# A change to a kernel

A Trainium2 kernel in Tile for eight cores. Each change is traced through the code before it is run; then its result is given, and at the end why.

## The inputs

From the reference program:

~~~python
kernel_name = 'mk_xattn_ffn_d1_seqx_r4_4ab581'
~~~

The reference program's inputs, by name, type and shape, before any split over the cores:

~~~text
x: bfloat16 [64, 128, 256]
ctx_1024: bfloat16 [64, 128, 256]
L0_xattn_Wq: bfloat16 [256, 256]
L0_xattn_bq: bfloat16 [256]
L0_xattn_Wk: bfloat16 [256, 256]
L0_xattn_bk: bfloat16 [256]
L0_xattn_Wv: bfloat16 [256, 256]
L0_xattn_bv: bfloat16 [256]
L0_ffn_Wg: bfloat16 [16, 256]
L0_ffn_W1: bfloat16 [16, 256, 256]
L0_ffn_b1: bfloat16 [16, 256]
L0_ffn_W2: bfloat16 [16, 256, 256]
L0_ffn_b2: bfloat16 [16, 256]
L0_ffn_W3: bfloat16 [16, 256, 256]
L0_ffn_b3: bfloat16 [16, 256]
~~~

## The kernel

This version passes the check below.

~~~python
import contextlib
from concourse import bass, mybir
import concourse.dve_ops as dve_ops
from concourse.masks import make_identity, make_upper_triangular
bf16 = mybir.dt.bfloat16
f16 = mybir.dt.float16
f32 = mybir.dt.float32
i32 = mybir.dt.int32
i16 = mybir.dt.int16
u16 = mybir.dt.uint16
AF = mybir.ActivationFunctionType
OP = mybir.AluOpType
AX = mybir.AxisListType
ET = mybir.EngineType
CORES = ("core_a", "core_b", "hbm")
GROUP = [list(range(8))]
NC4 = 4
NT = 512
NHI = 144
SLOTS = NHI * 16
IDXW = 180
GW = 516
CW = 720
def input_shard_spec():
    return {
        "x": (CORES, None, None),
        "ctx_1024": (CORES, None, None),
        "L0_ffn_W1": (CORES, None, None),
        "L0_ffn_W2": (CORES, None, None),
        "L0_ffn_W3": (CORES, None, None),
    }
def bc(ap, n):
    return ap.to_broadcast(list(ap.shape[:-1]) + [n])
def kernel(tc, ins, outs):
    nc = tc.nc
    x, ctx = ins["x"], ins["ctx_1024"]
    out = outs[0]
    V, S, G, P = nc.vector, nc.scalar, nc.gpsimd, nc.tensor
    with contextlib.ExitStack() as es:
        sb = es.enter_context(tc.sbuf_pool(name="sb", bufs=1))
        wk = es.enter_context(tc.sbuf_pool(name="wk", bufs=2))
        es1 = es.enter_context(contextlib.ExitStack())
        sa = es1.enter_context(tc.sbuf_pool(name="sa", bufs=1))
        wa = es1.enter_context(tc.sbuf_pool(name="wa", bufs=2))
        pm = es.enter_context(tc.psum_pool(name="pm", bufs=1))
        xs = sa.tile([128, 8, 256], bf16, name="xs")
        cs = sa.tile([128, 8, 256], bf16, name="cs")
        wraw = sa.tile([128, 2, 3, 2, 256], bf16, name="wraw")
        wqkv = sa.tile([128, 3, 2, 256], bf16, name="wqkv")
        wq, wkk, wv = wqkv[:, 0], wqkv[:, 1], wqkv[:, 2]
        br = sb.tile([128, 128], bf16, name="br")
        b3z = sb.tile([128, 256], bf16, name="b3z")
        b2z = sb.tile([64, 4, 256], bf16, name="b2z")
        bvb = sa.tile([128, 256], bf16, name="bvb")
        ones = sb.tile([128, 128], f16, name="ones")
        V.memset(br[:], 0.0)
        V.memset(b3z[:], 0.0)
        V.memset(b2z[:], 0.0)
        V.memset(ones[:], 1.0)
        def ld(eng, dst, src, a, n):
            eng.dma_start(out=dst[:, a:a + n, :], in_=src[a:a + n, :, :].rearrange("c p d -> p c d"))
        def ldw(eng, i, n):
            eng.dma_start(out=wqkv[:, i], in_=ins["L0_xattn_" + n][:, :].rearrange("(d p) f -> p d f", p=128))
        idf = sb.tile([128, 128], f32, name="idf")
        idb = sb.tile([128, 128], bf16, name="idb")
        idh = sb.tile([128, 128], f16, name="idh")
        make_identity(nc, idf[:])
        G.tensor_copy(out=idb[:], in_=idf[:])
        ld(nc.sync, xs, x, 0, 4)
        ld(nc.scalar, cs, ctx, 0, 4)
        ldw(nc.scalar, 2, "Wv")
        ldw(nc.sync, 1, "Wk")
        ldw(nc.sync, 0, "Wq")
        for k, n in enumerate(("W1", "W3", "W2")):
            for e in range(2):
                nc.sync.dma_start(out=wraw[:, e, k, :, :], in_=ins["L0_ffn_" + n][e, :, :].rearrange("(m p) d -> p m d", p=128))
            if k == 0:
                ld(nc.sync, cs, ctx, 4, 4)
                ld(nc.sync, xs, x, 4, 4)
        warm = sb.tile([128, 1], f32, name="warm")
        S.activation(warm[:], ones[:, 0:1], AF.Exp)
        G.dma_start(out=br[96:98, :], in_=ins["L0_xattn_bq"][:].rearrange("(m p) -> m p", p=128))
        G.dma_start(out=br[98:100, :], in_=ins["L0_xattn_bk"][:].rearrange("(m p) -> m p", p=128))
        G.dma_start(out=br[0:32, :], in_=ins["L0_ffn_b1"][:, :].rearrange("e (m p) -> (e m) p", p=128))
        G.dma_start(out=br[64:96, :], in_=ins["L0_ffn_Wg"][:, :].rearrange("e (m p) -> (e m) p", p=128))
        G.tensor_copy(out=idh[:], in_=idf[:])
        G.dma_start(out=bvb[:], in_=ins["L0_xattn_bv"][:].rearrange("(o f) -> o f", o=1).to_broadcast([128, 256]))
        G.dma_start(out=b3z[0:16, :], in_=ins["L0_ffn_b3"][:, :])
        for c in range(4):
            G.dma_start(out=b2z[16 * c:16 * c + 16, c, :], in_=ins["L0_ffn_b2"][:, :])
        it = sb.tile([128, 128], i32, name="it")
        G.iota(it[:], pattern=[[1, 128]], base=128, channel_multiplier=-1)
        it8 = sb.tile([128, 8], i32, name="it8")
        itt = sb.tile([128, 8], i32, name="itt")
        G.iota(it8[:], pattern=[[1, 8]], base=0, channel_multiplier=0)
        G.iota(itt[:], pattern=[[0, 8]], base=0, channel_multiplier=1)
        ith = sb.tile([128, NHI], i32, name="ith")
        G.iota(ith[:], pattern=[[1, NHI]], base=0, channel_multiplier=0)
        itk = sb.tile([128, 16], i32, name="itk")
        G.iota(itk[:], pattern=[[128, 4], [0, 4]], base=0, channel_multiplier=1)
        ut = sb.tile([128, 128], f16, name="ut")
        make_upper_triangular(nc, ut[:], val=1.0, diag=False)
        gpad = sb.tile([128, 4, 8], f32, name="gpad")
        G.memset(gpad[:], -1e30)
        offs = [sb.tile([128, 17], f32, name=f"off{h}") for h in range(2)]
        idxs = [sb.tile([128, IDXW], u16, name=f"idx{h}") for h in range(2)]
        idxc = [sb.tile([128, 144], u16, name=f"idxc{h}") for h in range(2)]
        for h in range(2):
            G.memset(offs[h][:], 0.0)
            G.memset(idxs[h][:], 0)
            G.memset(idxc[h][:], 0)
        ihi = sb.tile([128, NHI, 16], f16, name="ihi")
        G.tensor_copy(out=ihi[:], in_=ith[:].rearrange("p (f o) -> p f o", o=1).to_broadcast([128, NHI, 16]))
        Yts = [sb.tile([128, SLOTS + NT, 2], bf16, name=f"Yt{h}") for h in range(2)]
        selrep = sb.tile([128, 128], f32, name="selrep")
        rep16 = sb.tile([16, 128], f16, name="rep16")
        bm = sb.tile([128, 8], f32, name="bm")
        tok16 = sb.tile([128, 16], f16, name="tok16")
        wall = [sb.tile([128, 8, 3, 2, 256], bf16, name=f"wall{j}") for j in range(2)]
        wt = [sb.tile([128, 3, 2, 256], bf16, name=f"wt{j}") for j in range(2)]
        bcol = sb.tile([128, 128], f32, name="bcol")
        wgT = sb.tile([128, 2, 16], bf16, name="wgT")
        x1 = sb.tile([128, 8, 256], f32, name="x1")
        XT = [sb.tile([128, NT, 2], bf16, name=f"XT{h}") for h in range(2)]
        scs = [sb.tile([128, 4, 16], f32, name=f"sc{h}") for h in range(2)]
        wsl = [sb.tile([128, SLOTS + NT], f16, name=f"wsl{h}") for h in range(2)]
        xT = sa.tile([128, 2, 1024], f16, name="xT")
        cT = sa.tile([128, 2, 1024], bf16, name="cT")
        qT = sa.tile([128, 2, 1024], f16, name="qT")
        kT = sa.tile([128, 2, 1024], f16, name="kT")
        Vv = sa.tile([128, 8, 256], f16, name="Vv")
        fin = sb.tile([128, 2, NC4 * 256], bf16, name="fin")
        R = {}
        def pr_(dt, shape):
            return pm.tile(shape, dt, name="r", bufs=2)
        def p1_(dt, shape):
            return pm.tile(shape, dt, name="p1", bufs=2)
        def p3_(dt, shape):
            return pm.tile(shape, dt, name="p3", bufs=2)
        def py_(dt, shape):
            return pm.tile(shape, dt, name="py")
        def run(*gens):
            live = list(gens)
            while live:
                for g in list(live):
                    try:
                        next(g)
                    except StopIteration:
                        live.remove(g)
        def gap(n):
            for _ in range(n):
                yield
        def lock(*gens):
            live = list(gens)
            while live:
                for g in list(live):
                    if next(g, 1) == 1:
                        live.remove(g)
                yield
        def step(g, n):
            for _ in range(n):
                if next(g, 1) == 1:
                    return False
            return True
        def chain(*gs):
            for g in gs:
                yield from g
        def consts():
            V.tensor_scalar(it[:], it[:], 15, None, OP.bitwise_and)
            V.tensor_scalar(itt[:], itt[:], 4, None, OP.logical_shift_right)
            V.tensor_scalar(selrep[:], it[:], 0, None, OP.is_equal)
            V.tensor_tensor(bm[:], itt[:], it8[:], OP.is_equal)
            V.tensor_copy(out=tok16[:], in_=itk[:])
            V.tensor_copy(out=rep16[:], in_=selrep[0:16, :])
        def bias_cols():
            tp = pr_(bf16, [128, 128])
            P.transpose(tp[:], br[:], idb[:])
            S.copy(bcol[:, 0:96], tp[:, 0:96])
            S.copy(bcol[:, 98:100], tp[:, 98:100])
            S.activation(bcol[:, 96:98], tp[:, 96:98], AF.Identity, scale=1.0 / 16)
            S.copy(wgT[:], tp[:, 64:96].rearrange("p (e m) -> p m e", m=2))
        def weights(j):
            tw = py_(bf16, [128, 3, 2, 2, 128])
            for k in range(3):
                for m in range(2):
                    for d in range(2):
                        P.transpose(tw[:, k, d, m, :], wraw[:, j, k, m, d * 128:(d + 1) * 128], idb[:])
            S.copy(wt[j][:].rearrange("p k d i -> p (k d i)"), tw[:].rearrange("p k d m q -> p (k d m q)"))
            o = wall[j][:].rearrange("p r k d i -> p r (k d i)")
            with tc.collective(replica_groups=GROUP, shared_outs=[o], sems=1) as cc:
                (recv,) = cc.sems
                cc.remote_dma_broadcast_einops(o, wt[j][:].rearrange("p k d i -> p (k d i)"), remote_sem=recv, repeat="R p f -> S p R f")
                cc.wait_inc(recv, 16, acquire=[o])
        def layernorm2(src, dst):
            st = wk.tile([128, 2, 6], f32, name="st")
            mv = wk.tile([128, 2, 2], f32, name="mv")
            rst = wk.tile([128, 2], f32, name="rs")
            ve = wk.tile([128, 2], f32, name="ve")
            si = wk.tile([128, 2], i32, name="si")
            hv = wk.tile([128, 2], f32, name="hv")
            t = wk.tile([128, 2], f32, name="nt")
            rs = rst[:]
            for c in range(2):
                V.bn_stats(out=st[:, c, :], in_=src(c))
                yield
            for c in range(2):
                V.bn_aggr(out=mv[:, c, :], in_=st[:, c, :])
            yield
            V.tensor_scalar(ve[:], mv[:, :, 1], 1e-5, None, OP.add)
            yield
            V.tensor_scalar(si[:], ve[:].bitcast(i32), 1, None, OP.logical_shift_right)
            V.tensor_scalar(hv[:], ve[:], -0.5, None, OP.mult)
            yield
            V.tensor_scalar(rs.bitcast(i32), si[:], -1.0, float(0x5F3759DF), OP.mult, OP.add)
            yield
            for _ in range(2):
                V.tensor_tensor(t[:], rs, rs, OP.mult)
                yield
                V.tensor_tensor(t[:], t[:], hv[:], OP.mult)
                yield
                V.scalar_tensor_tensor(rs, t[:], 1.5, rs, OP.add, OP.mult)
                yield
            for c in range(2):
                V.tensor_scalar(dst(c), src(c), mv[:, c, 0:1], rst[:, c:c + 1], OP.subtract, OP.mult)
                yield
        def front_kv(g):
            hs = slice(g * 256, (g + 1) * 256)
            ty = p1_(bf16, [128, 2, 256])
            for c in range(2):
                for d in range(2):
                    P.transpose(ty[:, d, c * 128:(c + 1) * 128], cs[:, 2 * g + c, d * 128:(d + 1) * 128], idb[:])
            S.copy(cT[:, :, hs], ty[:])
            yield
            pv = p1_(f32, [128, 2, 256])
            for c2 in range(2):
                c = 2 * g + c2
                for d in range(2):
                    P.matmul(pv[:, c2, :], cT[:, d, c * 128:(c + 1) * 128], wv[:, d, :], start=d == 0, stop=d == 1)
            S.copy(Vv[:, 2 * g:2 * g + 2, :], pv[:])
            yield
            if g == 0:
                bias_cols()
            if g == 1:
                kq = [pr_(f32, [128, 2, 256]) for _ in range(2)]
            elif g == 3:
                kq = py_(f32, [128, 2, 2, 256])
                kq = [kq[:, i] for i in range(2)]
            else:
                kq = [p3_(f32, [128, 2, 256]) for _ in range(2)]
            R["kq", g] = kq
            for f in range(2):
                for d in range(2):
                    P.matmul(kq[0][:, f, :], wkk[:, d, f * 128:(f + 1) * 128], cT[:, d, hs], start=d == 0, stop=d == 1)
            for f in range(2):
                S.activation(kT[:, f, hs], kq[0][:, f, :], AF.Identity, bias=bcol[:, 98 + f:99 + f])
            yield
        def front_q(g):
            hs = slice(g * 256, (g + 1) * 256)
            xn = wa.tile([128, 2, 256], f16, name="xn")
            G.tensor_tensor(x1[:, 2 * g:2 * g + 2, :], xs[:, 2 * g:2 * g + 2, :], bvb[:].rearrange("p (o f) -> p o f", o=1).to_broadcast([128, 2, 256]), OP.add)
            yield from layernorm2(lambda c: xs[:, 2 * g + c, :], lambda c: xn[:, c, :])
            tx = p1_(f16, [128, 2, 256])
            for c in range(2):
                for d in range(2):
                    P.transpose(tx[:, d, c * 128:(c + 1) * 128], xn[:, c, d * 128:(d + 1) * 128], idh[:])
            yield
            if g < 2:
                V.tensor_copy(out=xT[:, :, hs], in_=tx[:])
            else:
                S.copy(xT[:, :, hs], tx[:])
            kq = R["kq", g]
            for f in range(2):
                for d in range(2):
                    P.matmul(kq[1][:, f, :], wq[:, d, f * 128:(f + 1) * 128], xT[:, d, hs], start=d == 0, stop=d == 1)
            for f in range(2):
                S.activation(qT[:, f, hs], kq[1][:, f, :], AF.Identity, bias=bcol[:, 96 + f:97 + f], scale=1.0 / 16)
            yield
        def attn_p(g):
            p = p1_(f32, [128, 2, 128])
            for c in range(2):
                cc_ = slice((2 * g + c) * 128, (2 * g + c + 1) * 128)
                for f in range(2):
                    P.matmul(p[:, c, :], qT[:, f, cc_], kT[:, f, cc_], start=f == 0, stop=f == 1)
            yield
            nm = wk.tile([128, 2], f32, name="nm")
            V.tensor_reduce(nm[:], p[:], AX.X, OP.max, negate=True)
            yield
            pe = wa.tile([128, 2, 128], f16, name="pe")
            rsum = wa.tile([128, 2], f32, name="rsum")
            for c in range(2):
                S.activation(pe[:, c, :], p[:, c, :], AF.Exp, bias=nm[:, c:c + 1], scale=1.0, accum_out=rsum[:, c:c + 1])
            R["pe", g] = pe, rsum
            yield
        def attn_o(g):
            h = g // 2
            ps_ = pr_ if g < 2 else p1_
            pe, rsum = R["pe", g]
            pt = ps_(f16, [128, 2, 128])
            for c in range(2):
                P.transpose(pt[:, c, :], pe[:, c, :], idh[:])
            pts = wa.tile([128, 2, 128], f16, name="pts")
            S.copy(pts[:], pt[:])
            rinv = wk.tile([128, 2], f32, name="rinv")
            V.reciprocal(rinv[:], rsum[:])
            yield
            po = ps_(f32, [128, 2, 256])
            for c in range(2):
                P.matmul(po[:, c, :], pts[:, c, :], Vv[:, 2 * g + c, :], start=True, stop=True)
            yield
            for c in range(2):
                V.scalar_tensor_tensor(x1[:, 2 * g + c, :], po[:, c, :], rinv[:, c:c + 1], x1[:, 2 * g + c, :], OP.mult, OP.add)
            yield
        def attn_g(g):
            h = g // 2
            ps_ = pr_
            xn2 = wa.tile([128, 2, 256], f32, name="xn2")
            yield from layernorm2(lambda c: x1[:, 2 * g + c, :], lambda c: xn2[:, c, :])
            yield from gap(1)
            tg = ps_(f32, [128, 2, 256])
            for c in range(2):
                for d in range(2):
                    P.transpose(tg[:, d, c * 128:(c + 1) * 128], xn2[:, c, d * 128:(d + 1) * 128], idf[:])
            yield from gap(4)
            q0 = (g % 2) * 256
            lT = wa.tile([128, 2, 256], bf16, name="lT")
            xh = XT[h][:, q0:q0 + 256, :].rearrange("p n d -> p d n")
            S.copy(xh, tg[:])
            yield from gap(4)
            V.tensor_tensor(lT[:], tg[:], xh, OP.subtract)
            yield from gap(4)
            pg = ps_(f32, [128, 2, 16])
            for c in range(2):
                for i in range(2):
                    for d in range(2):
                        src = XT[h][:, q0 + c * 128:q0 + (c + 1) * 128, d] if i == 0 else lT[:, d, c * 128:(c + 1) * 128]
                        P.matmul(pg[:, c, :], src, wgT[:, d, :], start=i == 0 and d == 0, stop=i == 1 and d == 1)
            yield from gap(3)
            V.tensor_copy(out=scs[h][:, 2 * (g % 2):2 * (g % 2) + 2, :], in_=pg[:])
            yield
        def routing(h):
            sc = scs[h]
            scv = sc[:].rearrange("p c (g e) -> p c g e", g=4)
            V.tensor_reduce(gpad[:, :, 0:4], scv, AX.X, OP.max)
            ex = wk.tile([128, 4, 16], f32, name="ex")
            S.activation(ex[:], sc[:], AF.Tanh, scale=0.5)
            yield
            g8 = wk.tile([128, 4, 8], f32, name="g8")
            for c in range(4):
                V.max(g8[:, c, :], gpad[:, c, :])
            yield
            gm = wk.tile([128, 4, 4, 1], f32, name="gm")
            V.tensor_tensor(gm[:, :, :, 0], gpad[:, :, 0:4], bc(g8[:, :, 1:2], 4), OP.is_lt)
            yield
            ms = wk.tile([128, 4, 16], f32, name="ms")
            V.scalar_tensor_tensor(ms[:].rearrange("p c (g e) -> p c g e", g=4), bc(gm[:], 4), -1e30, scv, OP.mult, OP.add)
            yield
            m8 = wk.tile([128, 4, 8], f32, name="m8")
            for c in range(4):
                V.max(m8[:, c, :], ms[:, c, :])
            yield
            M = wk.tile([128, 4, 16], f16, name="M")
            V.tensor_tensor(M[:], ms[:], bc(m8[:, :, 3:4], 16), OP.is_ge)
            s4 = wk.tile([128, 4, 4], f32, name="s4")
            S.activation(s4[:], m8[:, :, 0:4], AF.Tanh, scale=0.5)
            oh = wk.tile([128, 4, 4, 16], f32, name="oh")
            msb = ms[:].rearrange("p c (o e) -> p c o e", o=1).to_broadcast([128, 4, 4, 16])
            V.tensor_tensor(oh[:], msb, bc(m8[:, :, 0:4].rearrange("p c (k o) -> p c k o", o=1), 16), OP.is_equal)
            yield from gap(2)
            wkt = wk.tile([128, 4, 4], f32, name="wkt")
            ws = wk.tile([128, 4, 1], f32, name="ws")
            rk = pr_(f32, [128, 80])
            rkv = rk[:, 0:64].rearrange("p (c e) -> p c e", e=16)
            for c in range(4):
                P.matmul(rk[:, 64:80], ones[:], M[:, c, :], start=c == 0, stop=c == 3)
            for c in range(4):
                P.matmul(rkv[:, c, :], ut[:], M[:, c, :], start=True, stop=c == 0)
                for c2 in range(c):
                    P.matmul(rkv[:, c, :], ones[:], M[:, c2, :], start=False, stop=c2 == c - 1)
            yield from gap(2)
            V.tensor_scalar(s4[:], s4[:], 0.5, 0.5, OP.mult, OP.add)
            yield
            tot = rk[:, 64:80]
            pad = wk.tile([128, 16], i32, name="pad")
            V.tensor_scalar(pad[:], tot, 15.0, None, OP.add)
            V.tensor_reduce(ws[:, :, 0], s4[:], AX.X, OP.add)
            yield
            V.tensor_scalar(pad[:], pad[:], -16, None, OP.bitwise_and)
            V.tensor_scalar(ws[:], ws[:], 0.4, None, OP.mult)
            yield
            off = offs[h]
            V.tensor_tensor_scan(off[:, 1:17], pad[:], pad[:], 0.0, OP.add, OP.bypass)
            V.reciprocal(ws[:], ws[:])
            yield
            pf = wk.tile([128, 4, 1, 16], f32, name="pf")
            V.tensor_tensor(pf[:, :, 0, :], rkv, off[:, 0:16].rearrange("p (o e) -> p o e", o=1).to_broadcast([128, 4, 16]), OP.add)
            V.tensor_tensor(wkt[:], s4[:], bc(ws[:], 4), OP.mult)
            G.tensor_scalar(ex[:], ex[:], 0.5, 0.5, OP.mult, OP.add)
            G.tensor_tensor(ex[:], ex[:], M[:], OP.mult)
            wb = wk.tile([128, 64], bf16, name="wb")
            G.tensor_tensor(wb[:].rearrange("p (c e) -> p c e", e=16), ex[:], bc(ws[:], 16), OP.mult)
            R[h, "wb"] = wb
            yield
            pr = wk.tile([128, 4, 4, 16], f32, name="pr")
            V.tensor_tensor(pr[:], oh[:], pf[:].to_broadcast([128, 4, 4, 16]), OP.mult)
            yield
            pos = wk.tile([128, 16], f32, name="pos")
            V.tensor_reduce(pos[:].rearrange("p (c k) -> p c k", k=4), pr[:], AX.X, OP.add)
            yield
            hii = wk.tile([128, 1, 16], i16, name="hii")
            V.tensor_scalar(hii[:, 0, :], pos[:], 1.0 / 16, -0.46875, OP.mult, OP.add)
            yield
            lof = wk.tile([128, 1, 16], f16, name="lof")
            V.scalar_tensor_tensor(lof[:, 0, :], hii[:, 0, :], -16.0, pos[:], OP.mult, OP.add)
            yield
            lo1 = wk.tile([128, 16, 16], f16, name="lo1")
            ins = V.tensor_tensor(lo1[:], ihi[:, 0:16, :], lof[:].to_broadcast([128, 16, 16]), OP.is_equal)
            lo1t = wk.tile([128, 16, 16], f16, name="lo1t")
            G.tensor_tensor(lo1t[:], lo1[:], tok16[:].rearrange("p (o q) -> p o q", o=1).to_broadcast([128, 16, 16]), OP.mult)
            lo1w = wk.tile([128, 16, 16], f16, name="lo1w")
            G.tensor_tensor(lo1w[:], lo1[:], wkt[:].rearrange("p (o c) k -> p o (c k)", o=1).to_broadcast([128, 16, 16]), OP.mult)
            hi1 = wk.tile([128, NHI, 16], f16, name="hi1", bufs=1)
            yield from gap(1)
            for q in range(0, 16, 4):
                with tc.issue_after(ins.ins) if h == 0 else contextlib.nullcontext():
                    V.tensor_tensor(hi1[:, :, q:q + 4], ihi[:, :, q:q + 4], hii[:, :, q:q + 4].to_broadcast([128, NHI, 4]), OP.is_equal)
                yield from gap(1)
            yield from gap(4)
            pl = pr_(f32, [16, NHI])
            for q in range(16):
                P.matmul(pl[:], lo1t[:, :, q], hi1[:, :, q], start=q == 0, stop=q == 15)
            tab = sb.tile([1, 64], i32, name=f"tab{h}")
            V.tensor_scalar(tab[:, 0:16], rk[0:1, 64:80], 1.0, None, OP.max)
            V.tensor_copy(out=tab[:, 16:32], in_=off[0:1, 0:16])
            V.tensor_scalar(tab[:, 32:48], off[0:1, 0:16], 1.0 / 16, None, OP.mult)
            R[h, "tab"] = tab
            R.update({(h, "m8"): m8, (h, "s4"): s4, (h, "ex"): ex, (h, "M"): M, (h, "pos"): pos, (h, "ws"): ws})
            yield from gap(6)
            ls = wk.tile([16, NHI], f16, name="ls")
            S.copy(ls[:], pl[:])
            yield from gap(2)
            pi = pr_(f32, [128, NHI])
            P.matmul(pi[:], rep16[:], ls[:], start=True, stop=True)
            yield from gap(2)
            V.tensor_copy(out=idxs[h][:, 0:NHI], in_=pi[:])
            R[h, "idx"] = True
            yield
            plw = pr_(f32, [16, NHI])
            for q in range(16):
                P.matmul(plw[:], lo1w[:, :, q], hi1[:, :, q], start=q == 0, stop=q == 15)
            yield from gap(5)
            lw = wk.tile([16, NHI], f16, name="lw")
            S.copy(lw[:], plw[:])
            yield from gap(2)
            wv_ = wsl[h][:, 0:SLOTS].rearrange("p (f l) -> p l f", l=16)
            for a in range(0, 16, 3):
                n = min(3, 16 - a)
                px = pr_(f32, [128, 3, NHI])
                for i in range(n):
                    P.matmul(px[:, i, :], idh[0:16, a + i:a + i + 1].to_broadcast([16, 128]), lw[:], start=True, stop=True)
                yield from gap(2)
                S.copy(wv_[:, a:a + n, :], px[:, 0:n, :])
                R[h, "wsl"] = a + n == 16
                yield
        def routing_w(h):
            sc = scs[h]
            pos, wb = R[h, "pos"], R[h, "wb"]
            pq = wk.tile([128, 16, 8], f32, name="pq")
            V.tensor_tensor(pq[:], bc(pos[:].rearrange("p (a o) -> p a o", o=1), 8), bm[:].rearrange("p (o b) -> p o b", o=1).to_broadcast([128, 16, 8]), OP.mult)
            yield from gap(3)
            pc = pr_(f32, [128, 128])
            P.matmul(pc[:], selrep[:], pq[:].rearrange("p a b -> p (a b)"), start=True, stop=True)
            yield from gap(3)
            V.tensor_copy(out=idxc[h][:, 0:128], in_=pc[:])
            pw = pr_(bf16, [64, 128])
            P.transpose(pw[:], wb[:], idb[:])
            yield from gap(3)
            wT = sb.tile([64, 128], bf16, name=f"wT{h}")
            S.copy(wT[:], pw[:])
            R[h, "wT"] = wT
            yield
        sems = [tc.alloc_semaphore(f"cs{i}") for i in range(8)]
        nsem = [0]
        def crit(tiles, fn):
            s = sems[nsem[0] % 8]
            nsem[0] += 1
            with tc.tile_critical(done={(s, 1): tiles}):
                fn().then_inc(s, 1)
        K = {}
        def const_regs():
            for n, e in (("P", P), ("S", S), ("V", V)):
                for v in (1, 2):
                    K[n, v] = e.to_reg(v)
            K["V", 512] = V.to_reg(512)
        st = {}
        why = "counts of at most 512 tokens by construction"
        def load(h, engines, lo, key, mn, mx):
            _, v = nc.values_load_multi_w_load_instructions(R[h, "tab"][0:1, lo:lo + 16], engines=engines, min_val=mn, max_val=mx, skip_runtime_bounds_check_because=why)
            for i in range(16):
                st[h, key, i] = v[i]
        def e_gather(h, e):
            if e == 0:
                load(h, [ET.Pool], 32, "oc", 0, NHI)
            xgt = wk.tile([128, GW, 2], bf16, name="xgt", bufs=8)
            G.indirect_copy(xgt[:].bitcast(f32).rearrange("p a o -> p (a o)"), XT[h][:].bitcast(f32).rearrange("p a o -> p (a o)"), idxs[h][:, bass.ds(st[h, "oc", e], 33)], i_know_this_is_slow=True)
            st[h, "xgt", e] = xgt
        def e_load(h):
            load(h, [ET.PE, ET.Activation, ET.DVE], 0, "n", 1, 512)
            load(h, [ET.DVE], 16, "off", 0, SLOTS)
        def e_regs(h, e):
            if e % 2 == 0:
                ns = [st[h, "n", e + i] for i in range(2)]
                b = e % 4
                one, two = K["P", 1], K["P", 2]
                pad3 = [(one, one)] * 3
                pr = [P.shape_register(3 * (b + i) + j) for i in range(2) for j in range(3)]
                sh = [[(s, n)] + pad3 for n in ns for s in (two, one, 0)]
                P.move_shape(pr[0:3], sh[0:3])
                P.move_shape(pr[3:6], sh[3:6])
                one, two = K["S", 1], K["S", 2]
                S.move_shape([S.shape_register(b + i) for i in range(2)], [[(one, n)] + [(one, one)] * 3 for n in ns])
                one, two, big = K["V", 1], K["V", 2], K["V", 512]
                vs = []
                for i in range(2):
                    vs += [[(one, ns[i]), (big, two), (one, one), (one, one)], [(two, ns[i]), (one, two), (one, one), (one, one)]]
                V.move_shape([V.shape_register(4 * b + i) for i in range(4)], vs)
                vs = []
                for n in ns:
                    vs += [[(one, n), (one, one), (one, one), (one, one)], [(one, n), (0, two), (one, one), (one, one)]]
                V.move_shape([V.shape_register(4 * b + i) for i in range(4, 8)], vs)
        def p_regs(e):
            return [P.shape_register(3 * (e % 4) + j) for j in range(3)]
        def v_regs(e):
            b = 4 * (e % 4 - e % 2)
            return [V.shape_register(b + j) for j in (2 * (e % 2), 2 * (e % 2) + 1, 4 + 2 * (e % 2), 5 + 2 * (e % 2))]
        def e_w1(h, e, hook):
            if e and e % 2 == 0 or h and e == 0:
                e_regs(h, e)
            r2, r1, _ = p_regs(e)
            a1 = S.shape_register(e % 4)
            W, r, xgt = wall[e % 2], e // 2, st[h, "xgt", e]
            s1 = wk.tile([128, 2, NT], bf16, name="s1")
            for m in range(2):
                p1 = p1_(f32, [128, 512])
                for d in range(2):
                    P.matmul(p1[:].shape_from_register(r1), W[:, r, 0, d, m * 128:(m + 1) * 128], xgt[:, 0:NT, d].shape_from_register(r2), start=d == 0, stop=d == 1)
                S.activation(s1[:, m, :].shape_from_register(a1), p1[:].shape_from_register(a1), AF.Silu, bias=bcol[:, 2 * e + m:2 * e + m + 1])
                hook()
            st[h, "s1", e] = s1
        def e_w3(h, e, hook):
            r2, r1, r0 = p_regs(e)
            v0 = v_regs(e)[2]
            W, r, xgt, s1 = wall[e % 2], e // 2, st[h, "xgt", e], st[h, "s1", e]
            hh = wk.tile([128, 2, NT], bf16, name="hh")
            for m in range(2):
                p3 = p3_(f32, [128, 512])
                for d in range(2):
                    P.matmul(p3[:].shape_from_register(r1), W[:, r, 1, d, m * 128:(m + 1) * 128], xgt[:, 0:NT, d].shape_from_register(r2), start=d == 0, stop=False)
                P.matmul(p3[:].shape_from_register(r1), b3z[:, m * 128:(m + 1) * 128], idb[:, e:e + 1].to_broadcast([128, NT]).shape_from_register(r0), start=False, stop=True)
                V.custom_op(
                    dve_ops.TENSOR_TENSOR_REDUCE, out=hh[:, m, :].shape_from_register(v0), in0=p3[:].shape_from_register(v0),
                    in1=s1[:, m, :].shape_from_register(v0), s0=0.0, s1=1.0)
                hook()
            st[h, "hh", e] = hh
        def e_w2(h, e):
            r2, r1, _ = p_regs(e)
            v1, v2, _, v3 = v_regs(e)
            W, r, hh, Yt = wall[e % 2], e // 2, st[h, "hh", e], Yts[h]
            py = py_(f32, [128, 2, 512])
            for dd in range(2):
                for m in range(2):
                    P.matmul(py[:, dd, :].shape_from_register(r1), W[:, r, 2, m, dd * 128:(dd + 1) * 128], hh[:, m, :].shape_from_register(r1), start=m == 0, stop=m == 1)
            off = st[h, "off", e]
            crit([py, Yt, wsl[h]], lambda: V.custom_op(
                dve_ops.TENSOR_TENSOR_REDUCE, out=Yt[:, bass.ds(off, NT), :].rearrange("p n m -> p m n").shape_from_register(v2),
                in0=py[:].shape_from_register(v1),
                in1=wsl[h][:, bass.ds(off, NT)].rearrange("p (o n) -> p o n", o=1).to_broadcast([128, 2, NT]).shape_from_register(v3), s0=0.0, s1=1.0))
        COLS = ((0, 45, 720), (45, 64, 1020), (108, 21, 324))
        PARTS = ((0, 1), (1, 3), (3, 4))
        Q = {}
        def c_gather(h, j):
            a, n, w = COLS[j]
            if j == 0:
                Q[h] = wb_.tile([128, 2052, 2], bf16, name="Yg", bufs=1)
            G.indirect_copy(Q[h][:, 16 * a:16 * a + w, :].bitcast(f32).rearrange("p a o -> p (a o)"), Yts[h][:, 0:SLOTS, :].bitcast(f32).rearrange("p a o -> p (a o)"), idxc[h][:, a:a + n], i_know_this_is_slow=True)
        def c_chunk(h, j, c):
            Yg = Q[h]
            pk = pr_(f32, [128, 256])
            for d in range(2):
                P.matmul(pk[:, d * 128:(d + 1) * 128], R[h, "wT"][:], b2z[:, c, d * 128:(d + 1) * 128], start=True, stop=False)
                for k in range(4):
                    a = c * 512 + k * 128
                    P.matmul(pk[:, d * 128:(d + 1) * 128], Yg[:, a:a + 128, d], idb[:], start=False, stop=k == 3)
            yield
            V.tensor_tensor(fin[:, h, c * 256:(c + 1) * 256], pk[:], x1[:, 4 * h + c, :], OP.add)
            yield
        def c_send(h, i, lo_, hi_, both):
            n = hi_ - lo_
            ev = evs[i]
            cc = CC[0]
            cc.remote_dma_broadcast_einops(ev[:], fin[:, h, lo_ * 256:hi_ * 256], remote_sem=cc.sems[i], repeat="R p f -> S p R f")
            cc.wait_inc(cc.sems[i], 16, acquire=[ev[:]])
            for r0 in range(2):
                eng = nc.scalar if r0 and both else nc.sync
                for cq in range(n):
                    b0 = 4 * h + lo_ + cq
                    eng.dma_start(out=out[:, :, :].rearrange("(r b) p d -> b p r d", b=8)[b0][:, 4 * r0:4 * r0 + 4, :], in_=ev[:, 4 * r0:4 * r0 + 4, cq * 256:(cq + 1) * 256])
        def after(g, n):
            for _ in range(n):
                yield
            yield from g
        def call(f, *a):
            f(*a)
            yield
        def memset_y():
            for h in range(2):
                G.memset(Yts[h][:].bitcast(f32), 0.0)
        CC = [None]
        with contextlib.nullcontext():
            run(front_kv(0), front_kv(1), front_q(0), front_q(1))
            const_regs()
            consts()
            run(chain(attn_p(0), attn_o(0)), chain(attn_p(1), attn_o(1)))
            weights(0)
            memset_y()
            run(attn_g(0), attn_g(1))
            weights(1)
            run(routing(0))
            run(front_kv(2), front_kv(3))
            run(chain(front_q(2), attn_p(2), attn_o(2)), chain(front_q(3), attn_p(3), attn_o(3)))
            e_load(0)
            e_regs(0, 0)
            sides = [chain(lock(attn_g(2), attn_g(3)), routing_w(0))]
            step(sides[0], 8)
        with tc.manual_schedule(engines={ET.PE, ET.Activation, ET.DVE, ET.Pool}), contextlib.ExitStack() as es2:
            for e in range(8):
                e_gather(0, e)
            def half0():
                c_gather(0, 0)
                yield from gap(20)
                c_gather(0, 1)
                yield from gap(4)
                yield from c_chunk(0, 0, 0)
                yield from gap(12)
                c_gather(0, 2)
                yield from gap(4)
                yield from c_chunk(0, 1, 1)
                yield from c_chunk(0, 1, 2)
                yield from gap(12)
                yield from c_chunk(0, 2, 3)
                c_send(0, 0, 0, 4, False)
                yield
            def hook():
                for g in list(sides):
                    if not step(g, 1):
                        sides.remove(g)
            def w(f, t, *a):
                f(t // 16, t % 16, *a)
            todo = list(range(8, 32))
            w(e_w1, 0, hook)
            opened = False
            for t in range(32):
                w(e_w3, t, hook)
                if t:
                    while t == 17 and not R.get((1, "wsl")):
                        hook()
                    w(e_w2, t - 1)
                    hook()
                if t == 15:
                    e_load(1)
                if t == 16:
                    sides.append(half0())
                if t < 31:
                    while t + 1 in todo and not (t + 1 < 16 or (1, "idx") in R):
                        hook()
                    while todo and todo[0] <= t + 8 and (todo[0] < 16 or (1, "idx") in R):
                        w(e_gather, todo.pop(0))
                    w(e_w1, t + 1, hook)
                if not opened and not sides:
                    opened = True
                    es1.close()
                    wb_ = es.enter_context(tc.sbuf_pool(name="wb", bufs=1))
                    evs = [wb_.tile([128, 8, n * 256], bf16, name=f"ev{i}") for i, n in enumerate((4, 1, 2, 1))]
                    CC[0] = es2.enter_context(tc.collective(replica_groups=GROUP, shared_outs=[e[:] for e in evs], sems=4))
                    sides.append(chain(routing(1), routing_w(1)))
            w(e_w2, 31)
            while sides:
                hook()
            for j in range(3):
                c_gather(1, j)
            for j in range(3):
                for c in range(*PARTS[j]):
                    for _ in c_chunk(1, j, c):
                        pass
                c_send(1, j + 1, *PARTS[j], True)
~~~

## The check

Each version is built for the chip and then run in the instruction-level simulator with its race detector on. The run must end, and the outputs must be finite and agree with the reference within bounds. A version can fail by a data race, a semaphore race, a deadlock, NaN or inf, wrong values, a read of memory that it has not written, or a refusal by the build. The simulator fills memory that was never written with NaN and refuses most reads of bytes that still belong to an earlier tile. Tile gives a tile its slot at its first write; tiles of one tag take their slots in the order in which the code first writes them, while other ready work may be reordered; a deadlock over slots is found when the kernel is built. The race detector takes semaphore waits and drains, with what follows from them, as order. Queue order serves between TensorE's matmuls and transposes, except in the row-tile case below; on another engine it does not order a compute instruction's write after an earlier compute instruction's read, whatever the distance. It also counts as data races, when nothing orders them, two engines on one PSUM bank and 32-partition quadrant, reads included; two matmuls from different row tiles of one tiling mode into one bank and quadrant; and two Pool instructions in which different Q7 cores both read or both write the same 16 partitions, the cores being counted from each operand's start partition. A wait on an engine's compute instruction covers its earlier compute instructions. Most reads of SBUF or PSUM bytes last written under another tensor's name are refused, padding included.

## Change 1, to the kernel above

~~~diff
--- before.py
+++ after.py
@@ -2,6 +2,7 @@
 from concourse import bass, mybir
 import concourse.dve_ops as dve_ops
 from concourse.masks import make_identity, make_upper_triangular
+from concourse.replica_groups import get_cc_xor_peer_info
 bf16 = mybir.dt.bfloat16
 f16 = mybir.dt.float16
 f32 = mybir.dt.float32
@@ -467,10 +468,15 @@
             pq = wk.tile([128, 16, 8], f32, name="pq")
             V.tensor_tensor(pq[:], bc(pos[:].rearrange("p (a o) -> p a o", o=1), 8), bm[:].rearrange("p (o b) -> p o b", o=1).to_broadcast([128, 16, 8]), OP.mult)
             yield from gap(3)
-            pc = pr_(f32, [128, 128])
-            P.matmul(pc[:], selrep[:], pq[:].rearrange("p a b -> p (a b)"), start=True, stop=True)
+            pc = pr_(f32, [128, 136])
+            P.matmul(pc[:, 0:128], selrep[:], pq[:].rearrange("p a b -> p (a b)"), start=True, stop=True)
+            for i in range(2):
+                P.matmul(pc[0:1, 128 + 4 * i:132 + 4 * i], pos[:, 7 + 8 * i:8 + 8 * i], idf[:, 124:128], start=True, stop=True)
             yield from gap(3)
-            V.tensor_copy(out=idxc[h][:, 0:128], in_=pc[:])
+            V.tensor_copy(out=idxc[h][:, 0:128], in_=pc[:, 0:128])
+            left = sb.tile([1, 8], i32, name=f"left{h}")
+            V.tensor_copy(out=left[:], in_=pc[0:1, 128:136])
+            R[h, "left"] = left
             pw = pr_(bf16, [64, 128])
             P.transpose(pw[:], wb[:], idb[:])
             yield from gap(3)
@@ -574,15 +580,20 @@
                 dve_ops.TENSOR_TENSOR_REDUCE, out=Yt[:, bass.ds(off, NT), :].rearrange("p n m -> p m n").shape_from_register(v2),
                 in0=py[:].shape_from_register(v1),
                 in1=wsl[h][:, bass.ds(off, NT)].rearrange("p (o n) -> p o n", o=1).to_broadcast([128, 2, NT]).shape_from_register(v3), s0=0.0, s1=1.0))
-        COLS = ((0, 45, 720), (45, 64, 1020), (108, 21, 324))
-        PARTS = ((0, 1), (1, 3), (3, 4))
+        PARTS = ((0, 2), (2, 3), (3, 4))
         Q = {}
         def c_gather(h, j):
-            a, n, w = COLS[j]
             if j == 0:
-                Q[h] = wb_.tile([128, 2052, 2], bf16, name="Yg", bufs=1)
-            G.indirect_copy(Q[h][:, 16 * a:16 * a + w, :].bitcast(f32).rearrange("p a o -> p (a o)"), Yts[h][:, 0:SLOTS, :].bitcast(f32).rearrange("p a o -> p (a o)"), idxc[h][:, a:a + n], i_know_this_is_slow=True)
-        def c_chunk(h, j, c):
+                Q[h] = wb_.tile([128, 2048, 2], bf16, name="Yg", bufs=1)
+            a = 1024 * j
+            G.indirect_copy(Q[h][:, a:a + 1020, :].bitcast(f32).rearrange("p a o -> p (a o)"), Yts[h][:, 0:SLOTS, :].bitcast(f32).rearrange("p a o -> p (a o)"), idxc[h][:, 64 * j:64 * j + 64], i_know_this_is_slow=True)
+        def c_left_regs(h):
+            _, v = nc.values_load_multi_w_load_instructions(R[h, "left"][0:1, :], engines=[ET.DVE], min_val=0, max_val=SLOTS - 1, skip_runtime_bounds_check_because=why)
+            st[h, "left"] = v
+        def c_left(h, j):
+            for i in range(4):
+                V.tensor_copy(out=Q[h][:, 1024 * j + 1020 + i, :].bitcast(f32), in_=Yts[h][:, bass.ds(st[h, "left"][4 * j + i], 1), :].rearrange("p o m -> p (o m)").bitcast(f32))
+        def c_chunk(h, c):
             Yg = Q[h]
             pk = pr_(f32, [128, 256])
             for d in range(2):
@@ -593,17 +604,42 @@
             yield
             V.tensor_tensor(fin[:, h, c * 256:(c + 1) * 256], pk[:], x1[:, 4 * h + c, :], OP.add)
             yield
-        def c_send(h, i, lo_, hi_, both):
-            n = hi_ - lo_
+        def c_send(h, i, lo_, hi_):
+            cc, ev = CC[0], evs[i]
+            cc.remote_dma_broadcast_einops(ev[:], fin[:, h, lo_ * 256:hi_ * 256], remote_sem=cc.sems[i], repeat="R p f -> S p R f")
+        def c_wait(i):
+            CC[0].wait_inc(CC[0].sems[i], 16, acquire=[evs[i][:]])
+        def ov(h, lo_, cq):
+            return out[:, :, :].rearrange("(r b) p d -> b p r d", b=8)[4 * h + lo_ + cq]
+        def c_store(h, i, lo_, hi_, engs):
             ev = evs[i]
-            cc = CC[0]
-            cc.remote_dma_broadcast_einops(ev[:], fin[:, h, lo_ * 256:hi_ * 256], remote_sem=cc.sems[i], repeat="R p f -> S p R f")
-            cc.wait_inc(cc.sems[i], 16, acquire=[ev[:]])
-            for r0 in range(2):
-                eng = nc.scalar if r0 and both else nc.sync
-                for cq in range(n):
-                    b0 = 4 * h + lo_ + cq
-                    eng.dma_start(out=out[:, :, :].rearrange("(r b) p d -> b p r d", b=8)[b0][:, 4 * r0:4 * r0 + 4, :], in_=ev[:, 4 * r0:4 * r0 + 4, cq * 256:(cq + 1) * 256])
+            for cq in range(hi_ - lo_):
+                for r0 in range(2):
+                    engs[r0].dma_start(out=ov(h, lo_, cq)[:, 4 * r0:4 * r0 + 4, :], in_=ev[:, 4 * r0:4 * r0 + 4, cq * 256:(cq + 1) * 256])
+        def peer(arm):
+            return get_cc_xor_peer_info(arm.logical % 128, arm.logical % 8)
+        def p_send(h, i):
+            cc, ev, (lo_, hi_) = CC[0], evs[i], PARTS[i - 1]
+            for arm in tc.SwitchCoreId([ET.Pool], n=128):
+                r = arm.logical % 8
+                if r:
+                    to = peer(arm)
+                    cc.remote_dma(ev[:, r, :], fin[:, h, lo_ * 256:hi_ * 256], remote_sem=cc.sems[i], pid=to.peer_pid, routing_id=to.peer_routing_id, dma_engine_mask=to.peer_dma_mask)
+        def p_recv(h, *pieces):
+            for arm in tc.SwitchCoreId([ET.Pool, ET.SP, ET.Activation], n=128):
+                if arm.logical % 8 == 0:
+                    for i in pieces:
+                        n = sum(get_cc_xor_peer_info(arm.logical % 128 + r, r).peer_dma_mask.bit_count() for r in range(1, 8))
+                        CC[0].wait_inc(CC[0].sems[i], n, acquire=[evs[i][:]])
+                        p_store(h, i, *PARTS[i - 1], (nc.sync, nc.scalar))
+        def p_store(h, i, lo_, hi_, engs):
+            ev = evs[i]
+            for cq in range(hi_ - lo_):
+                o = ov(h, lo_, cq)
+                f = fin[:, h, (lo_ + cq) * 256:(lo_ + cq + 1) * 256]
+                engs[0].dma_start(out=o[:, 0:1, :], in_=f.rearrange("p (o d) -> p o d", o=1))
+                engs[0].dma_start(out=o[:, 1:4, :], in_=ev[:, 1:4, cq * 256:(cq + 1) * 256])
+                engs[1].dma_start(out=o[:, 4:8, :], in_=ev[:, 4:8, cq * 256:(cq + 1) * 256])
         def after(g, n):
             for _ in range(n):
                 yield
@@ -636,18 +672,23 @@
                 e_gather(0, e)
             def half0():
                 c_gather(0, 0)
-                yield from gap(20)
+                c_left_regs(0)
+                yield from gap(2)
+                c_left(0, 0)
+                yield from gap(18)
                 c_gather(0, 1)
+                yield
+                c_left(0, 1)
                 yield from gap(4)
-                yield from c_chunk(0, 0, 0)
+                yield from c_chunk(0, 0)
+                yield from c_chunk(0, 1)
                 yield from gap(12)
-                c_gather(0, 2)
-                yield from gap(4)
-                yield from c_chunk(0, 1, 1)
-                yield from c_chunk(0, 1, 2)
+                yield from c_chunk(0, 2)
+                yield from c_chunk(0, 3)
+                c_send(0, 0, 0, 4)
                 yield from gap(12)
-                yield from c_chunk(0, 2, 3)
-                c_send(0, 0, 0, 4, False)
+                c_wait(0)
+                c_store(0, 0, 0, 4, (nc.sync, nc.sync))
                 yield
             def hook():
                 for g in list(sides):
@@ -679,16 +720,26 @@
                     opened = True
                     es1.close()
                     wb_ = es.enter_context(tc.sbuf_pool(name="wb", bufs=1))
-                    evs = [wb_.tile([128, 8, n * 256], bf16, name=f"ev{i}") for i, n in enumerate((4, 1, 2, 1))]
+                    evs = [wb_.tile([128, 8, n * 256], bf16, name=f"ev{i}") for i, n in enumerate((4, 2, 1, 1))]
                     CC[0] = es2.enter_context(tc.collective(replica_groups=GROUP, shared_outs=[e[:] for e in evs], sems=4))
                     sides.append(chain(routing(1), routing_w(1)))
             w(e_w2, 31)
             while sides:
                 hook()
-            for j in range(3):
-                c_gather(1, j)
-            for j in range(3):
+            def chunks(j):
                 for c in range(*PARTS[j]):
-                    for _ in c_chunk(1, j, c):
+                    for _ in c_chunk(1, c):
                         pass
-                c_send(1, j + 1, *PARTS[j], True)
+            c_gather(1, 0)
+            c_left_regs(1)
+            c_left(1, 0)
+            c_gather(1, 1)
+            c_left(1, 1)
+            chunks(0)
+            p_send(1, 1)
+            chunks(1)
+            p_send(1, 2)
+            p_recv(1, 1)
+            chunks(2)
+            p_send(1, 3)
+            p_recv(1, 2, 3)
~~~

### Trace

1. The diff in order.
 - One import, `get_cc_xor_peer_info`.
 - `routing_w`: `pc` grows from [128, 128] to [128, 136] f32 (tag `r`), with two new matmuls into row 0, columns 128–135. A new `left{h}` [1, 8] i32 tile in `sb` is written by VectorE.
 - `COLS` goes. `PARTS` becomes (0,2), (2,3), (3,4). `Yg` shrinks from 2052 to 2048. `c_gather` runs twice with 64 index columns and 1020 outputs. `c_left_regs` loads eight DVE registers, and `c_left` copies four columns per half.
 - `c_send` is split into send, wait and store. `p_send`, `p_recv` and `p_store` send half 1 to one core per group, inside `SwitchCoreId` arms.
 - `half0` and the tail are reordered. `evs` widths go from (4, 1, 2, 1) to (4, 2, 1, 1).

2. The new matmuls. Does `pc` still fit one bank, and does `start=True` three times destroy the first result? 136 × 4 = 544 bytes, under 2048. The Trainium skill's PSUM page says `first_mm` clears status bits over the bank and quadrants, not data. No group accumulates here: each is one matmul with start and stop, on columns 0–127, 128–131 and 132–135. The data stays. All three use row tile 0 and are ordered on TensorE.

3. Are the values right? `lhsT` is `pos[:, 7:8]` [128, 1] and `rhs` is `idf[:, 124:128]`, so out[0, j] = pos[124+j, 7]. For i = 1 it is pos[124+j, 15]. The gather list is wrapped: `pc[q, a*8+b]` = pos[16b + q%16, a], so flat index n = 128a + token. Index 1020 gives a = 7, token 124; index 2044 gives a = 15, token 124. `c_gather` j = 0 writes 0–1019 and j = 1 writes 1024–2043. Missing are 1020–1023 and 2044–2047, exactly the eight entries of `left`. Operands are fp32, as in the neighbouring `selrep` product, and the integers stay below 2304.

4. Who writes `left` before it is loaded? VectorE writes `left[:]` from `pc[0:1, 128:136]`, both [1, 8], one PSUM input, into a full tile. `routing_w(0)` is in `sides` from the start, and `half0` enters at t = 16. `c_gather` uses `wb_`, which exists only after the first `sides` list has emptied, so `routing_w(0)` has finished by then. For h = 1, `while sides: hook()` precedes `c_left_regs(1)`. `pos` of each half sits in one of two `wk` slots, and only two halves allocate it.

5. Does `c_left` stay legal and in range? The destination `Q[h][:, 1024*j+1020+i, :].bitcast(f32)` is [128, 1], 4-byte aligned at 4 × (1024j + 1020 + i). The largest column is 2047, inside 2048. The source is `Yts[h][:, bass.ds(v, 1), :]`, two bf16 viewed as one f32, also [128, 1]. The bound is `SLOTS - 1` = 2303, inside the 2816-slot `Yt`. An fp32-to-fp32 copy of two finite bf16 moves one word; a finite high half cannot form NaN.

6. Can `c_left` read `Yt` before the expert writes land? `e_w2` writes `Yt` in `crit` with `done={(s, 1): tiles}` naming `Yt`. `e_w2(15)` for half 0 is called at t = 16 ahead of `sides.append(half0())`. For half 1, `w(e_w2, 31)` precedes the tail. The Vector page warns that DRAIN does not make a same-engine read-after-write safe, so a wait is needed; the tile listed in `done` carries it. The dynamic read names that same tile.

7. Does Pool's second gather collide with VectorE's copy in `Yg`? Ranges 1024–2043 and 1020–1023 are disjoint, and the tile is tracked. `c_chunk(h, 1)` reads columns 512–1023, `c_chunk(h, 3)` reads 1536–2047; both follow `c_left(h, 0)` and `c_left(h, 1)`. In `half0` both halves are gathered and patched before the first chunk. `Q[1]` takes the single `Yg` slot after chunk (0, 3), whose matmuls are already issued.

8. Registers and space. DVE gains eight loaded values while h = 1 holds up to 16 `n` and 16 `off`. At t = 15 half 1's 32 were already loaded on top of a few from half 0, so the peak rises by only a few; the register limit is in no printed line. `Yg` loses 16 bytes per partition, `left` adds two small tiles, and `evs` still totals eight chunks.

9. Half 0's send. Core by core: broadcast into `evs[0]`, 12 steps of gap, wait 16 on `sems[0]`, then stores. Every core sends before it waits, so no cycle forms. `acquire` covers `ev` before the stores read it.

10. Half 1's send. A core with r = logical % 8 nonzero writes `ev[:, r, :]` on peer logical XOR r, which is the group's core 0. For core 5, r = 5, the peer is 0; for core 15, r = 7, the peer is 8. Slots 1–7 are each written once. Is slot 0 read unwritten? `p_store` takes row 0 from `fin` and rows 1:4 and 4:8 from `ev`, so no.

11. Can `sems[i]` be met by a wrong mix? The wait count n sums the bits of all seven senders' masks, computed with the same helper, sender id and r. Each of `sems[1..3]` serves one piece, so only the full set reaches n.

12. Does `p_recv(1, 1)` before `p_send(1, 3)` block? Core 0 sends nothing, and the other seven never wait there, so pieces always arrive. `chunks(2)` writes `fin` columns 768–1023, apart from those being sent.

13. Cores 1–7 now write no half-1 output rows themselves. Whether their `out` is compared is not in the printed lines. The `p_store` rows on core 0 are complete: 0, 1–3 and 4–7, for both chunks of piece 1 and one each of pieces 2 and 3.

14. Weighing. No certain fault emerged. What remains are the unseen limits on registers and on which core's output is compared. The riskiest new access is VectorE's dynamic read of `Yt`, closed by `crit([py, Yt, wsl[h]]` with its `done` semaphore; the point-to-point receive is closed by the full mask sum. The forecast is a pass.

Verdict before the run: it passes the check (chance of passing: 66 in 100).

### Result

The version passed the check.

## Why change 1 passed

A near version read memory that it had not written, or went out of bounds:

~~~text
concourse.bass_interp.WorkerFailure: Worker process crashed during simulation: 2 (exit code 1), 3 (exit code 1), 4 (exit code 1), 5 (exit code 1), 6 (exit code 1), 7 (exit code 1), 8 (exit code 1)
Worker 2 raised RuntimeError: Attempt to read data for sbuf tensor ev1_1282 (id: 203) accessed memory that's potentially conflicting with
- xT_206 (line 128, id: 52)
(The other workers' errors are in this exception's `raised`, and on stderr.)
~~~

From that version to this one (the hunks that bear on the fault; 5 others are left out):

~~~diff
--- before.py
+++ after.py
@@ -616,9 +626,11 @@
                     to = peer(arm)
                     cc.remote_dma(ev[:, r, :], fin[:, h, lo_ * 256:hi_ * 256], remote_sem=cc.sems[i], pid=to.peer_pid, routing_id=to.peer_routing_id, dma_engine_mask=to.peer_dma_mask)
-                for k in also if r == 0 else ():
-                    p_wait(arm, k)
-        def p_wait(arm, i):
-            n = sum(get_cc_xor_peer_info(arm.logical % 128 + r, r).peer_dma_mask.bit_count() for r in range(1, 8))
-            CC[0].wait_inc(CC[0].sems[i], n, acquire=[evs[i][:]])
+        def p_recv(h, *pieces):
+            for arm in tc.SwitchCoreId([ET.Pool, ET.SP, ET.Activation], n=128):
+                if arm.logical % 8 == 0:
+                    for i in pieces:
+                        n = sum(get_cc_xor_peer_info(arm.logical % 128 + r, r).peer_dma_mask.bit_count() for r in range(1, 8))
+                        CC[0].wait_inc(CC[0].sems[i], n, acquire=[evs[i][:]])
+                        p_store(h, i, *PARTS[i - 1], (nc.sync, nc.scalar))
         def p_store(h, i, lo_, hi_, engs):
             ev = evs[i]
@@ -713,22 +727,19 @@
             while sides:
                 hook()
-            two = (nc.sync, nc.scalar)
             def chunks(j):
                 for c in range(*PARTS[j]):
-                    for _ in c_chunk(1, j, c):
+                    for _ in c_chunk(1, c):
                         pass
             c_gather(1, 0)
+            c_left_regs(1)
+            c_left(1, 0)
             c_gather(1, 1)
+            c_left(1, 1)
             chunks(0)
-            p_send(1, 1, *PARTS[0])
-            c_gather(1, 2)
+            p_send(1, 1)
             chunks(1)
-            p_send(1, 2, *PARTS[1], also=(1,))
-            p_store(1, 1, *PARTS[0], two)
+            p_send(1, 2)
+            p_recv(1, 1)
             chunks(2)
-            p_send(1, 3, *PARTS[2], also=(2,))
-            p_store(1, 2, *PARTS[1], two)
-            for arm in tc.SwitchCoreId([ET.Pool], n=128):
-                if arm.logical % 8 == 0:
-                    p_wait(arm, 3)
-            p_store(1, 3, *PARTS[2], two)
+            p_send(1, 3)
+            p_recv(1, 2, 3)
~~~

The change could most easily have broken at the reads of `ev`. `p_send` fills `ev[:, r, :]` only on the core with `logical % 8 == 0`, since each of the other seven sends to its XOR peer and receives nothing for half 1. The line that keeps this right is `if arm.logical % 8 == 0:` in `p_recv`, which encloses both the `wait_inc` and `p_store(h, i, *PARTS[i - 1], (nc.sync, nc.scalar))`.

In the near version `p_store(1, 1, *PARTS[0], two)` and its two siblings stood outside any arm, so every core ran them. The count was announced only in the r == 0 arm. The join after the arms pads the other arms up to that count, so the stores on the other seven cores were released with nothing delivered.

The message fits: seven workers, 2 to 8, crashed, and worker 2 was reading `ev1`, whose bytes still belonged to `xT`. `es1.close()` had freed `xT` before `wb_` reused the space. The pairing of workers 2 to 8 with cores 1 to 7 is likely, not printed. The refusal of foreign bytes is the checker's stated rule; who writes `ev` comes from the code. On a chip, not run.

The trace in hindsight. The pass was forecast on sound but incomplete reasons. Steps 10 and 11 rightly cover the receiving core: all seven slots arrive there, under a full count. Step 10 asked about unwritten data for slot 0 alone. Step 13 noted that cores 1–7 store no half-1 rows, without drawing that this is what keeps their empty `ev` unread.

Step 9 is wrong to count "wait 16 on `sems[0]`" as something the core does between the send and the stores. `wait_inc` executes nothing by default; the later stores from `ev` wait. Its conclusion that no cycle forms stands, since no send depends on those stores.

Step 8's "the peak rises by only a few" is a guess: eight `left` values are loaded per half, and the limit is unprinted. Step 7 rests the slot reuse on matmuls "already issued", which is not completion.

The result settles the doubts over registers and over which core's output counts.

To carry over. When an all-to-all exchange becomes a send to one core, check that every read of the receive buffer sits in the arm of the core that receives; announcing the count in that arm alone does not keep the others from reading.
